# A change to a kernel

A Trainium2 kernel in Tile for eight cores. Each change is traced through the code before it is run; then its result is given, and at the end why.

## The reference

~~~python
import numpy as np
import jax
import jax.numpy as jnp
def _softmax(x, axis=-1):
    return jax.nn.softmax(x, axis=axis)
def _gelu(x):
    return jax.nn.gelu(x, approximate=True)
def _silu(x):
    return jax.nn.silu(x)
def _sigmoid(x):
    return jax.nn.sigmoid(x)
def _layernorm(x, axis=-1, eps=1e-05):
    m = jnp.mean(x, axis=axis, keepdims=True)
    v = jnp.var(x, axis=axis, keepdims=True)
    return (x - m) / jnp.sqrt(v + eps)
def _scatter_add(tgt, idx, src, axis=0):
    return tgt.at[idx].add(src)
def _segment_sum(src, seg, n):
    return jax.ops.segment_sum(src, seg, n)
kernel_name = 'mk_adj_resnorm_d2_adj_r2_f4ddbf'
def setup_float32(seed: int=0):
    np.random.seed(seed)
    _w = jnp.asarray
    def _rec_inputs():
        import jax
        import jax.numpy as jnp
        _gk = jax.random.key(0)
        x = -0.000125 + 0.9999 * jax.random.normal(jax.random.fold_in(_gk, 1), (128, 128, 128), jnp.float32)
        _a = jax.random.bernoulli(jax.random.fold_in(_gk, 2), 0.0625, (128, 128))
        _a = jnp.logical_or(_a, jnp.swapaxes(_a, -1, -2))
        _a = jnp.logical_or(_a, jnp.eye(128, dtype=bool))
        _af = _a.astype(jnp.float32)
        _af = _af * jax.random.uniform(jax.random.fold_in(_gk, 3), (128, 128), jnp.float32, 0.05, 0.000488281)
        adj = _af
        return (x, adj)
    x, adj = _rec_inputs()
    def _L0_gnn_setup():
        import jax, jax.numpy as jnp
        import numpy as np
        B, T, D, H = (64, 1024, 128, 128)
        MAX_SKIP = 4
        def _lstm_last(Wih, Whh, bih, bhh, xs):
            N, _, Hd = xs.shape
            bias = bih + bhh
            def step(carry, x_t):
                h, c = carry
                g = x_t @ Wih.T + h @ Whh.T + bias
                i, f, gg, o = jnp.split(g, 4, axis=-1)
                c = jax.nn.sigmoid(f) * c + jax.nn.sigmoid(i) * jnp.tanh(gg)
                h = jax.nn.sigmoid(o) * jnp.tanh(c)
                return ((h, c), None)
            init = (jnp.zeros((N, Hd), xs.dtype), jnp.zeros((N, Hd), xs.dtype))
            (h_last, _), _ = jax.lax.scan(step, init, jnp.swapaxes(xs, 0, 1))
            return h_last
        key = jax.random.key(0)
        ks = jax.random.split(key, 8)
        s = 0.05
        x = jax.random.normal(ks[0], (B, T, D), jnp.float32)
        adj = jax.random.uniform(ks[1], (T, T), jnp.float32) / T
        Wg0 = jax.random.normal(ks[2], (D, H), jnp.float32) * s
        bg0 = jnp.zeros((H,), jnp.float32)
        Wg1 = jax.random.normal(ks[3], (H, H), jnp.float32) * s
        bg1 = jnp.zeros((H,), jnp.float32)
        Wih = jax.random.normal(ks[4], (MAX_SKIP, 4 * H, H), jnp.float32) * s
        Whh = jax.random.normal(ks[5], (MAX_SKIP, 4 * H, H), jnp.float32) * s
        bih = jax.random.normal(ks[6], (MAX_SKIP, 4 * H), jnp.float32) * s
        bhh = jax.random.normal(ks[7], (MAX_SKIP, 4 * H), jnp.float32) * s
        return dict(x=x, adj=adj, Wg0=Wg0, bg0=bg0, Wg1=Wg1, bg1=bg1, Wih=Wih, Whh=Whh, bih=bih, bhh=bhh)
    _L0_gnn_all = _L0_gnn_setup()
    _L0_gnn_in = {k: v for k, v in _L0_gnn_all.items() if k in ('Wg0', 'bg0', 'Wg1', 'bg1', 'Wih', 'Whh', 'bih', 'bhh')}
    del _L0_gnn_all
    def _L1_gnn_setup():
        import jax, jax.numpy as jnp
        import numpy as np
        B, N, IN_DIM, OUT_DIM, H = (2, 2048, 128, 128, 4)
        HEAD_DIM = OUT_DIM // H
        EDGE_P = 0.01
        key = jax.random.key(0)
        k1, k2, k3 = jax.random.split(key, 3)
        h = jax.random.normal(k1, (B, N, IN_DIM), dtype=jnp.float32)
        W = jax.random.normal(k2, (IN_DIM, 3 * OUT_DIM), dtype=jnp.float32) / np.sqrt(IN_DIM)
        adj = (jax.random.uniform(k3, (N, N)) < EDGE_P).astype(jnp.float32)
        adj = jnp.maximum(adj, jnp.eye(N, dtype=jnp.float32))
        return {'h': h, 'W': W, 'adj': adj}
    _L1_gnn_all = _L1_gnn_setup()
    _L1_gnn_in = {k: v for k, v in _L1_gnn_all.items() if k in ('W',)}
    del _L1_gnn_all
    return {'x': x, 'adj': adj, 'L0_gnn_Wg0': _L0_gnn_in['Wg0'], 'L0_gnn_bg0': _L0_gnn_in['bg0'], 'L0_gnn_Wg1': _L0_gnn_in['Wg1'], 'L0_gnn_bg1': _L0_gnn_in['bg1'], 'L0_gnn_Wih': _L0_gnn_in['Wih'], 'L0_gnn_Whh': _L0_gnn_in['Whh'], 'L0_gnn_bih': _L0_gnn_in['bih'], 'L0_gnn_bhh': _L0_gnn_in['bhh'], 'L1_gnn_W': _L1_gnn_in['W']}
def reference_float32(x, adj, L0_gnn_Wg0, L0_gnn_bg0, L0_gnn_Wg1, L0_gnn_bg1, L0_gnn_Wih, L0_gnn_Whh, L0_gnn_bih, L0_gnn_bhh, L1_gnn_W):
    import jax
    import jax.numpy as jnp
    def _L0_gnn_ref(x, adj, Wg0, bg0, Wg1, bg1, Wih, Whh, bih, bhh):
        import jax, jax.numpy as jnp
        import numpy as np
        B, T, D, H = (64, 1024, 128, 128)
        MAX_SKIP = 4
        def _lstm_last(Wih, Whh, bih, bhh, xs):
            N, _, Hd = xs.shape
            bias = bih + bhh
            def step(carry, x_t):
                h, c = carry
                g = x_t @ Wih.T + h @ Whh.T + bias
                i, f, gg, o = jnp.split(g, 4, axis=-1)
                c = jax.nn.sigmoid(f) * c + jax.nn.sigmoid(i) * jnp.tanh(gg)
                h = jax.nn.sigmoid(o) * jnp.tanh(c)
                return ((h, c), None)
            init = (jnp.zeros((N, Hd), xs.dtype), jnp.zeros((N, Hd), xs.dtype))
            (h_last, _), _ = jax.lax.scan(step, init, jnp.swapaxes(xs, 0, 1))
            return h_last
        h = jax.nn.relu(jnp.einsum('ts,bsh->bth', adj, x @ Wg0 + bg0))
        h = jax.nn.relu(jnp.einsum('ts,bsh->bth', adj, h @ Wg1 + bg1))
        Bv, Tv, Hd = h.shape
        for p in range(1, MAX_SKIP + 1):
            nw = Tv // p
            wins = h[:, :nw * p, :].reshape(Bv * nw, p, Hd)
            last = _lstm_last(Wih[p - 1], Whh[p - 1], bih[p - 1], bhh[p - 1], wins)
            idx = jnp.arange(nw) * p + (p - 1)
            h = h.at[:, idx, :].set(last.reshape(Bv, nw, Hd))
        return h
    def _L1_gnn_ref(h, W, adj):
        import jax, jax.numpy as jnp
        import numpy as np
        B, N, IN_DIM, OUT_DIM, H = (2, 2048, 128, 128, 4)
        HEAD_DIM = OUT_DIM // H
        EDGE_P = 0.01
        Bn, Nn, _ = h.shape
        qkv = h @ W
        qkv = qkv.reshape(Bn, Nn, 3, H, HEAD_DIM).transpose(2, 0, 3, 1, 4)
        q, k, v = (qkv[0], qkv[1], qkv[2])
        mask = jnp.where(adj == 0, -jnp.inf, 0.0)
        scores = jnp.einsum('bhid,bhjd->bhij', q, k) / np.sqrt(HEAD_DIM) + mask
        attn = jax.nn.softmax(scores, axis=-1)
        out = jnp.einsum('bhij,bhjd->bhid', attn, v)
        return out.transpose(0, 2, 1, 3).reshape(Bn, Nn, OUT_DIM)
    x = _layernorm(x + _L0_gnn_ref(x, adj, L0_gnn_Wg0, L0_gnn_bg0, L0_gnn_Wg1, L0_gnn_bg1, L0_gnn_Wih, L0_gnn_Whh, L0_gnn_bih, L0_gnn_bhh), axis=-1)
    x = _layernorm(x + _L1_gnn_ref(x, L1_gnn_W, adj), axis=-1)
    return x
_drawn_inputs = setup_float32
def setup_float32(seed=0):
    import zlib
    import numpy as np
    out = dict(_drawn_inputs(seed))
    spreads = {'L0_gnn_bg0': (0.0, 0.8), 'L0_gnn_bg1': (0.0, 0.8)}
    factors = {'L0_gnn_Wg0': 8.0, 'L0_gnn_Wg1': 8.0, 'L0_gnn_Wih': 7.589, 'L0_gnn_Whh': 8.0}
    for name, (base, spread) in spreads.items():
        noise = np.random.default_rng([zlib.crc32(name.encode()), seed]).standard_normal(out[name].shape)
        drawn = base * np.exp(spread * noise) if base else spread * noise
        out[name] = jnp.asarray(drawn.astype(out[name].dtype))
    for name, factor in factors.items():
        out[name] = (out[name] * factor).astype(out[name].dtype)
    return out
def setup_inputs():
    return {k: jnp.asarray(v).astype(jnp.bfloat16) for k, v in setup_float32(0).items()}
def reference(**inputs):
    out = reference_float32(**{k: v.astype(jnp.float32) for k, v in inputs.items()})
    return jax.tree.map(lambda v: v.astype(jnp.bfloat16), out)
~~~

## The kernel

This version passes the check below. Parts that the changes do not touch are left out, as marked.

~~~python
from contextlib import ExitStack
import concourse.bass as bass
from concourse import mybir
from concourse.kernels.custom_comms.operand import get_peer_info
from concourse.libnrt import PhysicalAddress, logical_to_physical_core_id
from concourse.masks import make_identity
ACT = mybir.ActivationFunctionType
ALU = mybir.AluOpType
BF = mybir.dt.bfloat16
F32 = mybir.dt.float32
AX = mybir.AxisListType
# ... lines 12 to 39 stand in the diff
def c_act(n, sbuf=False, ptr=False):
    return 51 + 0.8333 * n + (42 if sbuf else 0) + (93 if ptr else 0)
def c_tt(n):
    return 69 + 0.52 * n
def c_dve(n):
    return 69 + 1.042 * n
def c_ts(n):
    return 69 + 0.26 * n
def c_pool_tt(n):
    return 145 + 1.9 * n
def c_pool_ts(n):
    return 160 + 0.8 * n
def c_pe(n):
    return PE_COL * max(64, n)
class Bank:
    def __init__(self, dt, size):
        self.dt, self.size = dt, size
        self.t = None
        self.first = None
        self.users = []
# ... lines 60 to 66 stand in the diff
        self.eng = None
class Plan:
    def __init__(self):
        self.ops = []
        self.writer = {}
# ... lines 72 to 80 stand in the diff
            self.readers.setdefault(k, []).append(o)
        for k in w:
            if k in self.writer:
                o.deps.add(self.writer[k])
# ... lines 85 to 96 left out
    def lat(self, a, b):
# ... lines 98 to 106 left out
    def order(self, nbanks, offset, tol):
        ops = self.ops
        inf = float("inf")
        for o in ops:
            o.ndeps, o.eng, o.est = len(o.deps), None, o.est0
            o.prio = offset.get(o.label, 0.0) - o.bl
            for b in o.banks:
                b.left = len(b.users)
        ready = [o for o in ops if o.ndeps == 0]
# ... lines 116 to 121 stand in the diff
            s2 = min(max(slots[i], slots[i + 1]) for i in range(0, nbanks, 2))
            for o in ready:
                t0 = o.est
                for b in o.banks:
                    if b.first is o:
# ... lines 127 to 133 stand in the diff
            pick = None
            for e, cands in best.items():
                m = min(c[0] for c in cands) + tol
                c = min((c for c in cands if c[0] <= m), key=lambda c: c[1:3])
                if pick is None or c[0] < pick[0]:
                    pick = c
# ... lines 140 to 145 stand in the diff
                        b.slot = min((i for i in range(nbanks) if slots[i] <= st + 0.01), key=lambda i: (slots[i ^ 1] < inf, -slots[i]))
                        slots[b.slot] = inf
                    else:
                        b.slot = max((i for i in range(0, nbanks, 2) if max(slots[i], slots[i + 1]) <= st + 0.01), key=lambda i: max(slots[i], slots[i + 1]))
# ... lines 150 to 162 left out
        return max(o.end for o in ops), sorted(ops, key=lambda o: (o.start, o.idx))
def core_of_rank(arm, r):
    return PhysicalAddress.from_phys(logical_to_physical_core_id(arm.logical - arm.logical % 8 + r, arm.node_id_4), node_id=arm.node_id_4)
def kernel(tc, ins, outs):
# ... lines 167 to 169 left out
    with ExitStack() as es:
        const = es.enter_context(tc.tile_pool(name="const", bufs=1))
        sb = es.enter_context(tc.tile_pool(name="sb", bufs=2))
        ps = es.enter_context(tc.tile_pool(name="ps", bufs=1, space=bass.MemoryType.PSUM))
        pl = Plan()
        ident = const.tile([128, 128], BF, name="ident")
# ... lines 176 to 199 left out
        b8 = const.tile([128, 4, 128], BF, name="b8")
# ... lines 201 to 208 left out
        wqkv = const.tile([128, 384], BF, name="wqkv")
# ... lines 210 to 214 left out
        xp = const.tile([128, 8, 2, 128], BF, name="xp")
# ... lines 216 to 218 left out
        wt = ps.tile([128, 256], F32, name="w", offset=6 * 2048)
        for _ in range(WARM):
# ... lines 221 to 228 stand in the diff
        for _ in range(2):
            nc.tensor.matmul(wt[:], idle[:, 0:128], idle[:], start=True, stop=True)
        nc.vector.tensor_copy(out=adjT[:], in_=pt0[:])
        selc = const.tile([128, 8], F32, name="selc")
        nc.vector.tensor_reduce(out=selc[:], in_=ident[:, :].rearrange("p (h c) -> p c h", h=4)[:, 0:8, :], axis=AX.X, op=ALU.max)
        sel = const.tile([128, 4, 128], BF, name="sel")
        nc.gpsimd.tensor_copy(out=sel[:], in_=selc[:, 0:4].unsqueeze(2).broadcast_to([128, 4, 128]))
# ... lines 236 to 252 stand in the diff
        def bc(ap, n):
            return ap.unsqueeze(1).broadcast_to([128, n, ap.shape[1]])
        evs = [const.tile([128, 8, 2 * 128], BF, name=f"ev{i}") for i in range(8)]
        def bank(dt=F32, size=1):
            return Bank(dt, size)
        def T(b):
            if b.t is None:
                b.t = ps.tile([128, 512 * b.size], b.dt, name="w", offset=b.slot * 2048)
            return b.t
        def eng_copy(e, out_, in_, mul=None):
            if e == "ACT":
                if mul is None:
                    nc.scalar.copy(out=out_, in_=in_)
                else:
                    nc.scalar.mul(out=out_, in_=in_, mul=mul)
            else:
                v = nc.vector if e == "DVE" else nc.gpsimd
                if mul is None:
                    v.tensor_copy(out=out_, in_=in_)
                else:
                    v.tensor_scalar(out=out_, in0=in_, scalar1=mul, scalar2=None, op0=ALU.mult)
        def mm(o, l, r, start, stop):
            nc.tensor.matmul(o, l, r, start=start, stop=stop, skip_group_check=True)
        def EV(n):
            return {"DVE": c_dve(n), "ACT": c_act(n)}
        def EVT(n):
            return {"DVE": c_tt(n), "ACT": c_act(n)}
        wT = {}
        def prep_w(p, nm):
            src = whh[:, p - 1] if nm == "hh" else (wih0[:, 0] if p == 0 else wih[:, p - 1])
# ... lines 283 to 285 left out
            def f1(e):
                for j in range(4):
                    nc.tensor.transpose(T(b)[:, j * 128:(j + 1) * 128], src[:, j, :], ident[:])
            def f2(e):
# ... lines 290 to 296 stand in the diff
            pl.op({"DVE": c_dve(512)} if p >= 1 else EV(512), f2, r=[b], w=[(nm, p)], banks=[b])
        def prep_b():
            b = bank()
# ... lines 300 to 306 stand in the diff
            kcol = const.tile([128, 4], F32, name="kcol")
            ext = const.tile([128, 1, 4, 128], BF, name="ext")
            nc.vector.tensor_tensor(kcol[:], ident[:, 0:4], ident[:, 4:8], op=ALU.add)
# ... lines 310 to 312 left out
        def prep_mask():
            adjpp = const.tile([128, 128], BF, name="adjpp")
            b = bank(BF)
            pl.op({"POOL": c_pool_ts(128)}, lambda e: nc.gpsimd.tensor_copy(out=adjpp[:].rearrange("p (two s) -> p two s", two=2), in_=adjp[:].rearrange("p (s two) -> p two s", two=2)),
                  r=["adjp"], w=["adjpp"])
            pl.op({"PE": c_pe(128)}, lambda e: nc.tensor.transpose(T(b)[:, 0:128], adjpp[:], ident[:]), r=["adjpp"], w=[b], banks=[b])
            def msk(o, i):
                nc.vector.tensor_scalar(out=o[:], in0=i, scalar1=0.0, scalar2=NEG, op0=ALU.is_equal, op1=ALU.mult)
# ... lines 321 to 326 stand in the diff
            W = NB * 128
            b1, b2, b3, b4 = (bank() for i in range(4))
            yT = sb.tile([128, W], BF, name=f"l0a{g}", tag=f"l0a{NB}", bufs=2)
            h1 = sb.tile([128, W], BF, name=f"l0b{g}", tag=f"l0b{NB}", bufs=2)
            zT = sb.tile([128, W], BF, name=f"l0c{g}", tag=f"l0c{NB}", bufs=2)
            hT = const.tile([128, NB, 128], BF, name=f"hT{g}")
            hTs[g] = hT
            def f1(e):
                for b in range(NB):
                    mm(T(b1)[:, b * 128:(b + 1) * 128], xg[:, b, :], adjT[:], b == 0, True)
            def f2(e):
# ... lines 338 to 340 left out
            def f3(e):
# ... lines 342 to 359 left out
        def lstm(g, p):
            hT = hTs[g]
            nw = 128 // p
# ... lines 363 to 369 stand in the diff
                if "t" not in d:
                    d["t"] = sb.tile([128, w], BF, name=f"{tag}{g}", tag=f"{tag}{g}", bufs=bufs)
                return d["t"]
            for s in range(p):
                last = s == p - 1
                gates = [k for k in GO if k != 1 or s > 0]
                xin = hT[:, :, s:nw * p:p]
                K = ("lg", g, p, s)
                lo = 1 - (s > 0)
                Lnx, tht, prt, hpt = ({} for _ in range(4))
                def L(a, b, d=Lcur):
                    return mk(d, "L", 640 * NB, 3)[:, a * N:b * N]
                def L5(d=Lcur):
                    return mk(d, "L", 640 * NB, 3)[:, 0:5 * N].rearrange("q (a n) -> q a n", a=5)
                def cd(d=Lnx):
                    return mk(d, "L", 640 * NB, 3)[:, 0:N]
                def th(d=tht):
                    return mk(d, "th", 128 * NB, 2)[:, 0:N]
                def pr(d=prt):
                    return mk(d, "pr", 128 * NB, 2)[:, 0:2 * N]
                def hp(d=hpt):
                    return mk(d, "hp", 64 * NB, 2)[:, 0:N]
# ... lines 392 to 400 stand in the diff
                def R(k, where=where):
                    b, c = where[k]
                    return T(b)[:, c:c + N]
                for b, d in regs:
# ... lines 405 to 417 stand in the diff
                              r=[("hT", g), ("ih", q)] + (["b8"] if merged else []) + ([("lg", g, p, s - 1, "gates")] if s else []), w=[b], banks=[b])
                    if s > 0:
                        def fh(e, ks=ks, R=R, hprev=hprev):
# ... lines 421 to 464 stand in the diff
                            nc.vector.scalar_tensor_tensor(cd(), pr()[:, 0:N], 0.5, pr()[:, N:2 * N], op0=ALU.mult, op1=ALU.add)
                        else:
                            nc.vector.tensor_tensor(cd(), pr()[:, 0:N], pr()[:, N:2 * N], op=ALU.add)
# ... lines 468 to 486 stand in the diff
            sk = [(key, "st", i) for i in range(n // 2)]
# ... lines 488 to 494 stand in the diff
                    m, r, c = st[:, b // 2, b % 2, 1:2], rs[:, b // 2, b % 2:b % 2 + 1], nb[:, b // 2, b % 2:b % 2 + 1]
                    if e == "ACT":
                        nc.scalar.activation(dst[:, b, :], u[:, b, :], ACT.Identity, scale=r, bias=c)
                    else:
                        v = nc.vector if e == "DVE" else nc.gpsimd
                        v.tensor_scalar(out=dst[:, b, :], in0=u[:, b, :], scalar1=m, scalar2=r, op0=ALU.subtract, op1=ALU.mult)
# ... lines 501 to 557 stand in the diff
                        r = slice(32 * h, 32 * h + 32)
# ... lines 559 to 578 stand in the diff
                    for j in range(2):
                        for h in range(4):
                            r = slice(32 * h, 32 * h + 32)
                            i = h % 2
                            o = T(S2[h // 2])[:, i * 512 + b * 128:i * 512 + (b + 1) * 128]
                            if j == 0:
# ... lines 585 to 603 stand in the diff
                        for h in range(4):
                            o = (par * 4 + h) * 33
                            for b2 in range(2):
                                b = pr * 2 + b2
                                c = b * 128 + par * 64
# ... lines 609 to 615 stand in the diff
                def fu(e, u2=u2, ao=ao, pr=pr):
# ... lines 617 to 625 stand in the diff
                        rank = arm.logical % 8
                        to = get_peer_info(arm.pa, core_of_rank(arm, 0))
                        cc.remote_dma(ev[:, rank, :], ob[:].rearrange("q b d -> q (b d)"), remote_sem=cc.sems[i],
                                      pid=to.peer_pid, routing_id=to.peer_routing_id, dma_engine_mask=to.peer_dma_mask)
                        if rank == 0:
                            inc = sum(get_peer_info(core_of_rank(arm, r), arm.pa).peer_dma_mask.bit_count() for r in range(8))
                            cc.wait_inc(cc.sems[i], inc, acquire=[ev[:]])
                            nc.sync.dma_start(out=ov[i], in_=ev[:])
# ... lines 634 to 636 left out
        pl.label = "l0 0"
        l0(0)
        pl.label = "prep"
# ... lines 640 to 648 left out
        pl.label = "mask"
        prep_mask()
        for g in range(NG):
# ... lines 652 to 663 stand in the diff
            with tc.manual_schedule():
                for o in seq:
                    o.fn(o.eng)
~~~

## The check

Each version is built for the chip and then run in the instruction-level simulator with its race detector on. The run must end, and the outputs must be finite and agree with the reference within bounds. A version can fail by a data race, a semaphore race, a deadlock, NaN or inf, wrong values, a read of memory that it has not written, or a refusal by the build. The simulator fills memory that was never written with NaN and refuses most reads of bytes that still belong to an earlier tile. Tile gives a tile its slot at its first write; tiles of one tag take their slots in the order in which the code first writes them, while other ready work may be reordered; a deadlock over slots is found when the kernel is built. The race detector takes semaphore waits and drains, with what follows from them, as order. Queue order serves between TensorE's matmuls and transposes, except in the row-tile case below; on another engine it does not order a compute instruction's write after an earlier compute instruction's read, whatever the distance. It also counts as data races, when nothing orders them, two engines on one PSUM bank and 32-partition quadrant, reads included; two matmuls from different row tiles of one tiling mode into one bank and quadrant; and two Pool instructions in which different Q7 cores both read or both write the same 16 partitions, the cores being counted from each operand's start partition. A wait on an engine's compute instruction covers its earlier compute instructions. Most reads of SBUF or PSUM bytes last written under another tensor's name are refused, padding included.

## Change 1, to the kernel above

~~~diff
--- before.py
+++ after.py
@@ -12,28 +12,31 @@
 NBS = (4, 4, 4, 4)
 NG = len(NBS)
 B0 = [sum(NBS[:g]) for g in range(NG)]
+TANH = ((3, 4),)
+UNITS = ((0, 0, 4), (1, 0, 4), (2, 0, 4), (3, 0, 4))
 NEG = -1.0e30
 EPS = 1e-5
 GROUPS = [list(range(8))]
-GO = (1, 0, 2, 3)
-POS = {1: 0, 0: 1, 2: 2, 3: 3}
+GO = (1, 0, 3, 2)
+POS = {1: 1, 0: 2, 3: 3, 2: 4}
 PE_COL = 0.515
 LAT = 150.0
 LAT_SAME = 128.0
 HOP = {('PE', 'ACT'): 197.0, ('PE', 'DVE'): 196.0, ('ACT', 'PE'): 163.0, ('DVE', 'PE'): 150.0, ('ACT', 'POOL'): 180.0, ('POOL', 'DVE'): 70.0,
        ('POOL', 'POOL'): 98.0, ('PE', 'PE'): 0.0, ('DVE', 'ACT'): 128.0, ('ACT', 'DVE'): 148.0, ('DVE', 'POOL'): 155.0, ('ACT', 'ACT'): 150.0, ('DVE', 'DVE'): 127.0, ('POOL', 'ACT'): 120.0}
 WARM = 12
+TABLE = 1283.0
 START = 2500.0
 LOADS = {("x", 0): 4100.0, "wg0": 4300.0, "bg0": 5000.0, "wg1": 4500.0, "bg1": 5200.0, ("w", "ih", 0): 4800.0, "b8": 5950.0, ("x", 1): 5950.0,
          ("w", "ih", 1): 7150.0, ("w", "ih", 2): 7150.0, ("w", "ih", 3): 7150.0, ("w", "hh", 1): 8350.0, ("w", "hh", 2): 8350.0,
          ("w", "hh", 3): 8350.0, ("x", 2): 9100.0, ("x", 3): 9800.0, "wqkv": 10100.0, "adjp": 10300.0, "xp": 11800.0}
-TOL = 41.8
+TOL = 0.0
 OFFSET = {
-    "attn 0": 503, "attn 1": 10603, "attn 2": 15874, "attn 3": 36297, "l0 0": -29284, "l0 1": -21156, "l0 2": -14571, "l0 3": 2442,
-    "lstm 0 1": -58920, "lstm 0 2": -6021, "lstm 0 3": 8114, "lstm 0 4": -28355, "lstm 1 1": 11690, "lstm 1 2": 3210, "lstm 1 3": -99056,
-    "lstm 1 4": -16371, "lstm 2 1": -59218, "lstm 2 2": 243736, "lstm 2 3": -7213, "lstm 2 4": 5269, "lstm 3 1": 21537, "lstm 3 2": 54392,
-    "lstm 3 3": -122743, "lstm 3 4": 9695, "mask": 101445, "norm 0": 243, "norm 1": -45132, "norm 2": -106980, "norm 3": 16154, "out 0": -41958,
-    "out 1": 28665, "out 2": -15664, "out 3": -43360, "prep": 6134, "prep 1": -171124, "prep 2": 4858, "prep 3": 1038,
+    "attn 0 0": -583969, "attn 1 1": -97325, "attn 2 2": -38096, "attn 3 3": -58355, "l0 0": -284952, "l0 1": -100085, "l0 2": -141070, "l0 3": 27645,
+    "lstm 0 1": -523096, "lstm 0 2": 135, "lstm 0 3": 16239, "lstm 0 4": -134506, "lstm 1 1": -152843, "lstm 1 2": 21141, "lstm 1 3": -246693,
+    "lstm 1 4": -131042, "lstm 2 1": -453528, "lstm 2 2": 435519, "lstm 2 3": 75845, "lstm 2 4": 59638, "lstm 3 1": -4599, "lstm 3 2": 25670,
+    "lstm 3 3": -428249, "lstm 3 4": -10096, "mask": 472693, "norm 0 0": -16700, "norm 1 1": 129278, "norm 2 2": -54970, "norm 3 3": -256116,
+    "out 0 0": 149656, "out 1 1": -12617, "out 2 2": 16215, "out 3 3": 214523, "prep": -2958, "prep 1": -389579, "prep 2": 206452, "prep 3": -129278,
 }
 def input_shard_spec():
     return {"x": (("core_a", "core_b", "hbm"), None, None)}
@@ -60,7 +63,7 @@
         self.slot = None
         self.left = 0
 class Op:
-    __slots__ = ("engs", "fn", "deps", "succ", "prio", "label", "bl", "banks", "ndeps", "est", "est0", "eng", "start", "end", "idx", "lat")
+    __slots__ = ("engs", "fn", "deps", "succ", "prio", "label", "bl", "banks", "ndeps", "est", "est0", "eng", "start", "end", "idx", "lat", "table")
     def __init__(self, engs, fn, label, est0):
         self.engs, self.fn, self.label, self.est0 = engs, fn, label, est0
         self.deps, self.succ, self.banks = set(), [], []
@@ -72,9 +75,9 @@
         self.readers = {}
         self.label = None
         self.arrive = {}
-    def op(self, engs, fn, r=(), w=(), banks=(), lat=None):
+    def op(self, engs, fn, r=(), w=(), banks=(), lat=None, table=0):
         o = Op(engs, fn, self.label, max([self.arrive.get(k, 0.0) for k in r], default=0.0))
-        o.idx, o.lat = len(self.ops), lat
+        o.idx, o.lat, o.table = len(self.ops), lat, table
         for k in r:
             if k in self.writer:
                 o.deps.add(self.writer[k])
@@ -116,6 +119,7 @@
         free = {"PE": START, "ACT": START, "DVE": START, "POOL": START, "DMA": 0.0}
         slots = [0.0] * nbanks
         done = 0
+        table = 1
         while ready:
             best = {}
             s1 = min(slots)
@@ -127,7 +131,8 @@
                         t0 = max(t0, s1 if b.size == 1 else s2)
                 if t0 == inf:
                     continue
-                fin, e, d = min((max(t0, free[e]) + d, e, d) for e, d in o.engs.items())
+                fin, e, d = min((max(t0, free[e]) + d + (TABLE if o.table not in (0, table) else 0.0), e, d) for e, d in o.engs.items())
+                d += TABLE if o.table not in (0, table) else 0.0
                 best.setdefault(e, []).append((fin - d, o.prio, o.idx, e, d, o))
             if not best:
                 return inf, None
@@ -140,6 +145,7 @@
             st, _, _, e, d, o = pick
             o.eng, o.start, o.end = e, st, st + d
             free[e] = o.end
+            table = o.table or table
             for b in o.banks:
                 if b.first is o:
                     if b.size == 1:
@@ -221,8 +227,8 @@
             nc.tensor.matmul(wt[:], idle[:, 0:128], idle[:], start=True, stop=True)
         ones = const.tile([128, 1], BF, name="ones")
         nc.vector.memset(ones[:], 1.0)
-        half = const.tile([128, 1], BF, name="half")
-        nc.vector.memset(half[:], 0.5)
+        first = const.tile([128, 1], BF, name="first")
+        nc.scalar.activation(first[:], ones[:], ACT.Sigmoid)
         adjT = const.tile([128, 128], BF, name="adjT")
         pt0 = ps.tile([128, 128], BF, name="w", offset=7 * 2048)
         nc.tensor.transpose(pt0[:], adj[:], ident[:])
@@ -236,17 +242,17 @@
         ind = const.tile([128, 4], BF, name="ind")
         for c, k in enumerate(GO):
             nc.vector.tensor_tensor(ind[:, c:c + 1], ident[:, k:k + 1], ident[:, k + 4:k + 5], op=ALU.add)
-        nc.vector.tensor_tensor(ind[:, 2:3], ind[:, 2:3], ind[:, 2:3], op=ALU.add)
-        gsc = const.tile([128, 512], BF, name="gsc")
+        nc.vector.tensor_tensor(ind[:, 3:4], ind[:, 3:4], ind[:, 3:4], op=ALU.add)
+        gsc = const.tile([128, 4], BF, name="gsc")
         nc.vector.memset(gsc[:], 1.0)
-        nc.vector.memset(gsc[:, 256:384], 2.0)
+        nc.vector.memset(gsc[:, 2:3], 2.0)
         nhalf = const.tile([128, 4], F32, name="nhalf")
         nc.gpsimd.memset(nhalf[:], -0.5)
         mask = const.tile([128, 128], BF, name="mask")
         maskT = const.tile([128, 128], BF, name="maskT")
-        mxs = [const.tile([128, 128], BF, name=f"mx{i}") for i in range(NG)]
-        vas = [const.tile([128, NBS[i] * 4, 33], BF, name=f"va{i}") for i in range(NG)]
-        for i in range(NG):
+        mxs = [const.tile([128, 128], BF, name=f"mx{i}") for i in range(len(UNITS))]
+        vas = [const.tile([128, UNITS[i][2] * 4, 33], BF, name=f"va{i}") for i in range(len(UNITS))]
+        for i in range(len(UNITS)):
             nc.gpsimd.memset(mxs[i][:], 0.0)
             nc.gpsimd.memset(vas[i][:, :, 32:33], 1.0)
         bcol = const.tile([128, 4], F32, name="bcol")
@@ -290,7 +296,7 @@
                 src_ = T(b)[:, 0:512].rearrange("i (j q) -> i q j", j=4)
                 dst = t[:].rearrange("i (q j) -> i q j", j=4)
                 if p >= 1:
-                    nc.vector.tensor_tensor(dst, src_, gsc[:].rearrange("i (q j) -> i q j", j=4), op=ALU.mult)
+                    nc.vector.tensor_tensor(dst, src_, bc(gsc[:], 128), op=ALU.mult)
                 else:
                     eng_copy(e, dst, src_)
             pl.op({"PE": 4 * c_pe(128)}, f1, r=[("w", nm, p)], w=[b], banks=[b])
@@ -300,7 +306,7 @@
             def f1(e):
                 for p in range(1):
                     for k in range(4):
-                        mm(T(b)[:, p * 4 + k:p * 4 + k + 1], ext[:, p, k, :], (ones if k == 2 else half)[:], p == 0 and k == 0, True)
+                        mm(T(b)[:, p * 4 + k:p * 4 + k + 1], ext[:, p, k, :], ones[:], p == 0 and k == 0, True)
             def f0(e):
                 for k in range(4):
                     nc.gpsimd.tensor_scalar(out=ext[:, :, k, :], in0=b8[:, 0:1, :], scalar1=kcol[:, k:k + 1], scalar2=None, op0=ALU.mult)
@@ -321,6 +327,10 @@
             pl.op({"DVE": 110}, lambda e: msk(mask, adjpp[:]), r=["adjpp"], w=["mask"])
             pl.op({"DVE": c_dve(128)}, lambda e: msk(maskT, T(b)[:, 0:128]), r=[b], w=["maskT"], banks=[b])
         hTs, ys = {}, {}
+        sforms = []
+        def sform():
+            sforms.append(("sigmoid", len(sforms)))
+            return sforms[-1]
         def l0(g):
             xg = xs[g]
             NB = NBS[g]
@@ -363,7 +373,7 @@
             NB = NBS[g]
             N = NB * nw
             q = p - 1
-            merged, stt = p >= 2, p >= 3
+            merged, stt = p >= 2, (g, p) in TANH
             TA = ACT.Tanh
             Lcur, hprev = {}, None
             def mk(d, tag, w, bufs):
@@ -392,9 +402,9 @@
                 if p == 1:
                     regs = [(bank(), {k: 0}) for k in gates]
                 elif p == 2:
-                    regs = [(bank(size=2), {0: 1, 2: 512 / N, 3: 512 / N + 1})] if s == 0 else [(bank(size=2), {1: 0, 0: 1, 2: 512 / N, 3: 512 / N + 1})]
+                    regs = [(bank(size=2), {k: POS[k] - 1 for k in gates})]
                 elif p == 3 and s > 0:
-                    regs = [(bank(size=2), {1: 0, 0: 1, 2: 512 / N, 3: 512 / N + 1})]
+                    regs = [(bank(size=2), {1: 0, 0: 1, 3: 2, 2: 512 / N})]
                 else:
                     regs = [(bank(), {k: i for i, k in enumerate(gates)})]
                 where = {k: (b, int(i * N + .5)) for b, d in regs for k, i in d.items()}
@@ -405,13 +415,9 @@
                     ks = list(d)
                     def fx(e, ks=ks, R=R, xin=xin, s=s, b=b):
                         if merged:
-                            if b.size == 2:
-                                for i in range(2):
-                                    a = 1 if i == 0 and s == 0 else 0
-                                    mm(T(b)[:, 512 * i + a * N:512 * i + 2 * N], b8[:, q, :], ind[:, 2 * i + a:2 * i + 2].unsqueeze(2).broadcast_to([128, 2 - a, N]), True, False)
-                            else:
-                                n = len(ks)
-                                mm(T(b)[:, 0:n * N], b8[:, q, :], ind[:, 4 - n:4].unsqueeze(2).broadcast_to([128, n, N]), True, False)
+                            runs = [(0, 0, 3), (512, 3, 4)] if p == 3 and s else ([(512 * i + (i == 0 and s == 0) * N, 2 * i + (i == 0 and s == 0), 2 * i + 2) for i in range(2)] if p == 2 else [(0, 4 - len(ks), 4)])
+                            for c, i, j in runs:
+                                mm(T(b)[:, c:c + (j - i) * N], b8[:, q, :], ind[:, i:j].unsqueeze(2).broadcast_to([128, j - i, N]), True, False)
                         for i, k in enumerate(ks):
                             mm(R(k), wT["ih", q][:, k * 128:(k + 1) * 128], xin, i == 0 and not merged, s == 0)
                     o = pl.op({"PE": len(ks) * (2 if merged else 1) * c_pe(N)}, fx,
@@ -421,44 +427,46 @@
                             for k in ks:
                                 mm(R(k), wT["hh", q][:, k * 128:(k + 1) * 128], hprev["t"][:, 0:N], False, True)
                         pl.op({"PE": len(ks) * c_pe(N)}, fh, r=[("h", g, p, s - 1), ("hh", q)], w=[b], banks=[b])
+                SG = ACT.Sigmoid
                 if merged:
                     b = regs[0][0]
                     n = len(gates)
-                    def fa(e, b=b, n=n, L=L):
-                        if b.size == 2 and n == 3:
-                            nc.scalar.activation(L(2, 5), T(b)[:, N:4 * N], TA, scale=0.5)
-                        elif b.size == 2:
-                            src = T(b)[:].rearrange("q (a n) -> q a n", a=2)[:, :, 0:2 * N]
-                            nc.scalar.activation(L(1, 5).rearrange("q (a n) -> q a n", a=2), src, TA, scale=0.5)
-                        else:
-                            nc.scalar.activation(L(5 - n, 5), T(b)[:, 0:n * N], TA, scale=0.5)
-                    pl.op({"ACT": c_act(n * N)}, fa, r=[b], w=[(K, "gates"), (K, "fi"), (K, "g"), (K, "o")], banks=[b])
-                else:
-                    for k in gates:
+                    g0 = where[gates[0]][1]
+                    def fa(e, b=b, n=n, g0=g0, L=L, a=5 - n, z=5):
+                        z = min(z, a + n)
+                        nc.scalar.activation(L(a, z), T(b)[:, g0:g0 + (z - a) * N], TA if stt else SG, scale=0.5 if stt else 1.0)
+                    def fg(e, L=L, R=R):
+                        nc.scalar.activation(L(4, 5), R(2), TA, scale=0.5)
+                    if stt and where[2][1] == g0 + (n - 1) * N:
+                        pl.op({"ACT": c_act(n * N)}, fa, r=[b], w=[(K, "gates"), (K, "fi"), (K, "g"), (K, "o")], banks=[b])
+                    else:
+                        pl.op({"ACT": c_act((n - 1) * N)}, lambda e, fa=fa: fa(e, z=4), r=[b], w=[(K, "fi"), (K, "o")] + ([] if stt else [sform()]), banks=[b], table=0 if stt else 1)
+                        pl.op({"ACT": c_act(N)}, fg, r=[b], w=[(K, "g"), (K, "gates")], banks=[b])
+                else:
+                    for k in (0, 2, 3):
                         def fa(e, k=k, L=L, R=R):
-                            c = POS[k] + 1
-                            nc.scalar.activation(L(c, c + 1), R(k), TA, scale=1.0 if k == 2 else 0.5, bias=bcol[:, q * 4 + k:q * 4 + k + 1])
-                        key = {0: "fi", 1: "f", 2: "g", 3: "o"}[k]
-                        pl.op({"ACT": c_act(N, ptr=True)}, fa, r=[where[k][0], "bcol"], w=[(K, key)] + ([(K, "gates")] if k == 3 else []), banks=[where[k][0]])
-                def fs(e, a, b, L=L):
-                    v = nc.vector if e == "DVE" else nc.gpsimd
-                    v.tensor_scalar(out=L(a, b), in0=L(a, b), scalar1=0.5, scalar2=0.5, op0=ALU.mult, op1=ALU.add)
-                pl.op({"DVE": c_ts(N), "POOL": c_pool_ts(N)}, lambda e, fs=fs: fs(e, 4, 5), r=[(K, "o")], w=[(K, "so")])
-                if not stt:
-                    a = 1 if s > 0 else 2
-                    pl.op({"DVE": c_ts((3 - a) * N)}, lambda e, a=a, fs=fs: fs(e, a, 3), r=[(K, "fi"), (K, "f")], w=[(K, "sfi")])
+                            nc.scalar.activation(L(POS[k], POS[k] + 1), R(k), TA if k == 2 else SG, bias=bcol[:, q * 4 + k:q * 4 + k + 1])
+                        key = {0: "fi", 2: "g", 3: "o"}[k]
+                        pl.op({"ACT": c_act(N, ptr=True)}, fa, r=[where[k][0], "bcol"], w=[(K, key)] + ([(K, "gates")] if k == 3 else []) + ([] if k == 2 else [sform()]),
+                              banks=[where[k][0]], table=0 if k == 2 else 1)
+                if stt:
+                    def fs(e, L=L):
+                        v = nc.vector if e == "DVE" else nc.gpsimd
+                        v.tensor_scalar(out=L(3, 4), in0=L(3, 4), scalar1=0.5, scalar2=0.5, op0=ALU.mult, op1=ALU.add)
+                    pl.op({"DVE": c_ts(N), "POOL": c_pool_ts(N)}, fs, r=[(K, "o")], w=[(K, "so")])
+                    def gate(o, t, v):
+                        nc.vector.scalar_tensor_tensor(o, t, 1.0, v, op0=ALU.add, op1=ALU.mult)
+                    ok, cost = (K, "so"), c_dve
+                else:
                     def gate(o, t, v):
                         nc.vector.tensor_tensor(o, t, v, op=ALU.mult)
-                    fik, cost = (K, "sfi"), c_tt
-                else:
-                    def gate(o, t, v):
-                        nc.vector.scalar_tensor_tensor(o, t, 1.0, v, op0=ALU.add, op1=ALU.mult)
-                    fik, cost = (K, "fi"), c_dve
+                    ok, cost = (K, "o"), c_tt
+                fik = (K, "fi")
                 if s == 0:
-                    pl.op({"DVE": cost(N)}, lambda e, cd=cd, L=L, gate=gate: gate(cd(), L(2, 3), L(3, 4)),
+                    pl.op({"DVE": cost(N)}, lambda e, cd=cd, L=L, gate=gate: gate(cd(), L(2, 3), L(4, 5)),
                           r=[fik, (K, "g")], w=[("c", g, p, s)])
                 else:
-                    pl.op({"DVE": cost(2 * N)}, lambda e, pr=pr, L5=L5, gate=gate: gate(pr().rearrange("q (a n) -> q a n", a=2), L5()[:, 1:3, :], L5()[:, 0:4:3, :]),
+                    pl.op({"DVE": cost(2 * N)}, lambda e, pr=pr, L5=L5, gate=gate: gate(pr().rearrange("q (a n) -> q a n", a=2), L5()[:, 1:3, :], L5()[:, 0:5:4, :]),
                           r=[fik, (K, "g"), ("c", g, p, s - 1)], w=[(K, "pr")])
                     def fc(e, pr=pr, cd=cd):
                         if stt:
@@ -468,19 +476,20 @@
                     pl.op({"DVE": cost(N)}, fc, r=[(K, "pr")], w=[("c", g, p, s)])
                 pl.op({"ACT": c_act(N, sbuf=True)}, lambda e, th=th, cd=cd: nc.scalar.activation(th(), cd(), TA, scale=0.5 if stt else 1.0), r=[("c", g, p, s)], w=[(K, "th")])
                 if not last:
-                    pl.op({"DVE": c_tt(N)}, lambda e, hp=hp, L=L, th=th: nc.vector.tensor_tensor(hp(), L(4, 5), th(), op=ALU.mult),
-                          r=[(K, "so"), (K, "th")], w=[("h", g, p, s)])
+                    pl.op({"DVE": c_tt(N)}, lambda e, hp=hp, L=L, th=th: nc.vector.tensor_tensor(hp(), L(3, 4), th(), op=ALU.mult),
+                          r=[ok, (K, "th")], w=[("h", g, p, s)])
                     hprev = hpt
                     Lcur = Lnx
                 else:
                     def fw(e, L=L, th=th):
-                        nc.vector.tensor_tensor(hT[:, :, p - 1:nw * p:p], L(4, 5).rearrange("q (b w) -> q b w", b=NB),
+                        nc.vector.tensor_tensor(hT[:, :, p - 1:nw * p:p], L(3, 4).rearrange("q (b w) -> q b w", b=NB),
                                                 th().rearrange("q (b w) -> q b w", b=NB), op=ALU.mult)
-                    pl.op({"DVE": c_tt(N) if p == 1 else c_dve(N)}, fw, r=[(K, "so"), (K, "th")], w=[("hT", g)])
+                    pl.op({"DVE": c_tt(N) if p == 1 else c_dve(N)}, fw, r=[ok, (K, "th")], w=[("hT", g)])
         def lnorm(key, u, n, ukey, dst, dkey):
-            st = sb.tile([128, n // 2, 2, 3], F32, name="st", tag=f"st{n}", bufs=4)
-            ve = sb.tile([128, n // 2, 2], F32, name="ve", tag=f"ve{n}", bufs=4)
-            rs = sb.tile([128, n // 2, 2], F32, name="rs", tag=f"rs{n}", bufs=4)
+            sfx = "_".join(str(c) for c in key)
+            st = const.tile([128, n // 2, 2, 3], F32, name=f"st{sfx}")
+            ve = const.tile([128, n // 2, 2], F32, name=f"ve{sfx}")
+            rs = const.tile([128, n // 2, 2], F32, name=f"rs{sfx}")
             for i in range(n // 2):
                 pl.op({"DVE": c_dve(256)}, lambda e, i=i: nc.vector.bn_stats(out=st[:, i].rearrange("q a c -> q (a c)"), in_=u[:, 2 * i:2 * i + 2, :].rearrange("q r d -> q d r")),
                       r=[ukey], w=[(key, "st", i)])
@@ -488,7 +497,7 @@
             pl.op({"POOL": 155}, lambda e: nc.gpsimd.tensor_scalar(out=ve[:], in0=st[:, :, :, 2], scalar1=1.0 / 128, scalar2=EPS, op0=ALU.mult, op1=ALU.add),
                   r=sk, w=[(key, "ve")])
             pl.op({"POOL": 345 + 160 * n}, lambda e: nc.gpsimd.tensor_tensor(rs[:].rearrange("q a r -> q (a r)"), ve[:].rearrange("q a r -> q (a r)"), nhalf[:, 0:n], op=ALU.pow), r=[(key, "ve")], w=[(key, "rs")])
-            nb = sb.tile([128, n // 2, 2], F32, name="nb", tag=f"nb{n}", bufs=4)
+            nb = const.tile([128, n // 2, 2], F32, name=f"nb{sfx}")
             pl.op({"DVE": 75}, lambda e: nc.vector.scalar_tensor_tensor(nb[:], st[:, :, :, 1], -1.0, rs[:], op0=ALU.mult, op1=ALU.mult), r=sk + [(key, "rs")], w=[(key, "nb")])
             for b in range(n):
                 def fa(e, b=b):
@@ -501,57 +510,57 @@
                 on_act = b >= n // 2
                 pl.op({"ACT": 387, "DVE": 223} if on_act else {"DVE": 223, "POOL": 763}, fa, r=[ukey, (key, "rs"), sk[b // 2]] + ([(key, "nb")] if on_act else []), w=[(dkey, b)])
         qks = {}
-        def l1a(g):
-            hT = hTs[g]
-            NB = NBS[g]
+        def l1a(k):
+            g, b0, NB = UNITS[k]
+            hT = hTs[g][:, b0:b0 + NB, :]
             W = NB * 128
-            P0 = B0[g] // 2
+            P0 = (B0[g] + b0) // 2
             b1, b2, bqk, bv = bank(BF), bank(BF), bank(size=2), bank()
-            u = sb.tile([128, NB, 128], BF, name=f"u{g}", tag=f"u{NB}", bufs=2)
-            y = const.tile([128, NB, 128], BF, name=f"y{g}")
-            ys[g] = y
-            yT = sb.tile([128, W], BF, name=f"yT{g}", tag=f"yT{NB}", bufs=2)
-            qk = const.tile([128, 2 * W], BF, name=f"qk{g}")
-            va = vas[g]
+            u = const.tile([128, NB, 128], BF, name=f"u{k}")
+            y = const.tile([128, NB, 128], BF, name=f"y{k}")
+            ys[k] = y
+            yT = const.tile([128, W], BF, name=f"yT{k}")
+            qk = const.tile([128, 2 * W], BF, name=f"qk{k}")
+            va = vas[k]
             def f1(e):
                 for i in range(NB):
                     nc.tensor.transpose(T(b1)[:, i * 128:(i + 1) * 128], hT[:, 2 * (i // 2):2 * (i // 2) + 2, i % 2:128:2], ident[:])
             pl.op({"PE": NB * c_pe(128)}, f1, r=[("hT", g)], w=[b1], banks=[b1])
             pl.op({"DVE": c_tt(W)}, lambda e: nc.vector.tensor_tensor(u[:].rearrange("q b d -> q (b d)"), T(b1)[:, 0:W], xp[:, P0:P0 + NB // 2].rearrange("q a c d -> q (a c d)"), op=ALU.add),
-                  r=[b1, "xp"], w=[("u", g)], banks=[b1])
-            lnorm(("ln1", g), u, NB, ("u", g), y, ("y", g))
+                  r=[b1, "xp"], w=[("u", k)], banks=[b1])
+            lnorm(("ln1", k), u, NB, ("u", k), y, ("y", k))
             def f2(e):
                 o = T(b2)[:, 0:W].rearrange("q (pr b two s) -> q pr b two s", pr=NB // 2, b=2, two=2)
                 for i in range(NB):
                     nc.tensor.transpose(o[:, i // 2, :, i % 2, :], y[:, i, :], ident[:])
-            pl.op({"PE": NB * c_pe(128)}, f2, r=[(("y", g), b) for b in range(NB)], w=[b2], banks=[b2])
-            pl.op(EVT(W), lambda e: eng_copy(e, yT[:], T(b2)[:, 0:W]), r=[b2], w=[("yT", g)], banks=[b2])
+            pl.op({"PE": NB * c_pe(128)}, f2, r=[(("y", k), b) for b in range(NB)], w=[b2], banks=[b2])
+            pl.op(EVT(W), lambda e: eng_copy(e, yT[:], T(b2)[:, 0:W]), r=[b2], w=[("yT", k)], banks=[b2])
             def fqk(e):
                 for i in range(2):
                     mm(T(bqk)[:, i * 512:i * 512 + W], wqkv[:, i * 128:(i + 1) * 128], yT[:], True, True)
-            pl.op({"PE": 2 * c_pe(W)}, fqk, r=[("yT", g), "wqkv"], w=[bqk], banks=[bqk])
-            pl.op(EV(2 * W), lambda e: eng_copy(e, qk[:].rearrange("q (a n) -> q a n", a=2), T(bqk)[:].rearrange("q (a n) -> q a n", a=2)[:, :, 0:W]), r=[bqk], w=[("qk", g)], banks=[bqk])
+            pl.op({"PE": 2 * c_pe(W)}, fqk, r=[("yT", k), "wqkv"], w=[bqk], banks=[bqk])
+            pl.op(EV(2 * W), lambda e: eng_copy(e, qk[:].rearrange("q (a n) -> q a n", a=2), T(bqk)[:].rearrange("q (a n) -> q a n", a=2)[:, :, 0:W]), r=[bqk], w=[("qk", k)], banks=[bqk])
             def f3(e):
                 for b in range(NB):
                     mm(T(bv)[:, b * 128:(b + 1) * 128], yT[:, b * 128:(b + 1) * 128], wqkv[:, 256:384], b == 0, True)
-            pl.op({"PE": NB * c_pe(128)}, f3, r=[("yT", g)], w=[bv], banks=[bv])
-            pl.op(EV(W), lambda e: eng_copy(e, va[:, :, 0:32], T(bv)[:, 0:W].rearrange("q (a c) -> q a c", c=32)), r=[bv], w=[("v", g)], banks=[bv])
-            qks[g] = (qk[:, 0:W], qk[:, W:2 * W], va)
+            pl.op({"PE": NB * c_pe(128)}, f3, r=[("yT", k)], w=[bv], banks=[bv])
+            pl.op(EV(W), lambda e: eng_copy(e, va[:, :, 0:32], T(bv)[:, 0:W].rearrange("q (a c) -> q a c", c=32)), r=[bv], w=[("v", k)], banks=[bv])
+            qks[k] = (qk[:, 0:W], qk[:, W:2 * W], va)
         ats = {}
-        def l1b(g):
-            qT, kT, va = qks[g]
-            mx = mxs[g]
-            NB = NBS[g]
+        def l1b(k):
+            qT, kT, va = qks[k]
+            mx = mxs[k]
+            NB = UNITS[k][2]
             W = NB * 128
-            nm = sb.tile([128, 128], BF, name=f"nm{g}", tag="nm", bufs=2)
-            at = sb.tile([128, 4, W], BF, name=f"at{g}", tag=f"at{NB}", bufs=2)
-            ats[g] = at
+            nm = const.tile([128, 128], BF, name=f"nm{k}")
+            at = const.tile([128, 4, W], BF, name=f"at{k}")
+            ats[k] = at
             S = [bank(size=2) for _ in range(2)]
             for hp in range(2):
                 def fm(e, S=S[hp]):
                     for i in range(2):
                         mm(T(S)[:, i * 512:i * 512 + W], ident[:], bc(mask[:], NB), True, False)
-                pl.op({"PE": 2 * c_pe(W)}, fm, r=[("qk", g), "mask"], w=[S[hp]], banks=[S[hp]])
+                pl.op({"PE": 2 * c_pe(W)}, fm, r=[("qk", k), "mask"], w=[S[hp]], banks=[S[hp]])
             def fs(e):
                 for b in range(NB):
                     for h in range(4):
@@ -559,20 +568,20 @@
                         c = slice(b * 128, (b + 1) * 128)
                         i = h % 2
                         mm(T(S[h // 2])[:, i * 512 + b * 128:i * 512 + (b + 1) * 128], qT[r, c], kT[r, c], False, True)
-            pl.op({"PE": NB * c_pe(128) + 100}, fs, r=[("qk", g)], w=S, banks=S)
+            pl.op({"PE": NB * c_pe(128) + 100}, fs, r=[("qk", k)], w=S, banks=S)
             for hp in range(2):
                 pl.op({"DVE": c_dve(2 * W)}, lambda e, S=S[hp], hp=hp: nc.vector.tensor_reduce(
                     out=mx[:].rearrange("q (h c) -> q h c", c=32)[:, 2 * hp:2 * hp + 2, 0:NB], in_=T(S)[:].rearrange("q (h n) -> q h n", h=2)[:, :, 0:W].rearrange("q h (b j) -> q h b j", b=NB), axis=AX.X, op=ALU.max),
-                    r=[S[hp]], w=[("mx", g, hp)], banks=[S[hp]])
+                    r=[S[hp]], w=[("mx", k, hp)], banks=[S[hp]])
             bm = bank(BF)
-            pl.op({"PE": c_pe(128)}, lambda e: nc.tensor.transpose(T(bm)[:, 0:128], mx[:], ident[:]), r=[("mx", g, h) for h in range(2)], w=[bm], banks=[bm])
-            pl.op({"DVE": c_tt(128), "ACT": c_act(128)}, lambda e: eng_copy(e, nm[:], T(bm)[:, 0:128], -1.0), r=[bm], w=[("nm", g)], banks=[bm])
+            pl.op({"PE": c_pe(128)}, lambda e: nc.tensor.transpose(T(bm)[:, 0:128], mx[:], ident[:]), r=[("mx", k, h) for h in range(2)], w=[bm], banks=[bm])
+            pl.op({"DVE": c_tt(128), "ACT": c_act(128)}, lambda e: eng_copy(e, nm[:], T(bm)[:, 0:128], -1.0), r=[bm], w=[("nm", k)], banks=[bm])
             S2 = [bank(size=2) for _ in range(2)]
             for hp in range(2):
                 def fm2(e, S=S2[hp]):
                     for i in range(2):
                         mm(T(S)[:, i * 512:i * 512 + W], ident[:], bc(maskT[:], NB), True, False)
-                pl.op({"PE": 2 * c_pe(W)}, fm2, r=[("mx", g, hp), "maskT"], w=[S2[hp]], banks=[S2[hp]])
+                pl.op({"PE": 2 * c_pe(W)}, fm2, r=[("mx", k, hp), "maskT"], w=[S2[hp]], banks=[S2[hp]])
             def ft(e):
                 for b in range(NB):
                     c = slice(b * 128, (b + 1) * 128)
@@ -585,19 +594,19 @@
                                 mm(o, kT[r, c], qT[r, c], False, False)
                             else:
                                 mm(o, sel[r, b, :], nm[r, :], False, True)
-            pl.op({"PE": 2 * NB * c_pe(128) + 100}, ft, r=[("nm", g), ("qk", g)], w=S2, banks=S2)
+            pl.op({"PE": 2 * NB * c_pe(128) + 100}, ft, r=[("nm", k), ("qk", k)], w=S2, banks=S2)
             for hp in range(2):
                 pl.op({"ACT": c_act(2 * W)}, lambda e, S=S2[hp], hp=hp: nc.scalar.activation(at[:, hp * 2:hp * 2 + 2, :], T(S)[:].rearrange("q (h n) -> q h n", h=2)[:, :, 0:W], ACT.Exp, scale=32.0 ** -0.5),
-                      r=[S2[hp]], w=[("at", g, hp)], banks=[S2[hp]])
-        def l1c(g):
-            at, y = ats[g], ys[g]
-            va = qks[g][2]
-            for pr in range(NBS[g] // 2):
-                key = ("ln2", g, pr)
-                ao = sb.tile([128, 8, 32], BF, name=f"ao{g}{pr}", tag="ao", bufs=2)
-                u2 = sb.tile([128, 2, 128], BF, name=f"u2{g}{pr}", tag="u2", bufs=3)
-                ob = sb.tile([128, 2, 128], BF, name=f"ob{g}{pr}", tag="ob", bufs=4)
-                rc = sb.tile([128, 8, 1], F32, name=f"rc{g}{pr}", tag="rc", bufs=3)
+                      r=[S2[hp]] + sforms, w=[("at", k, hp)], banks=[S2[hp]], table=2)
+        def l1c(k):
+            at, y = ats[k], ys[k]
+            va = qks[k][2]
+            for pr in range(UNITS[k][2] // 2):
+                key = ("ln2", k, pr)
+                ao = const.tile([128, 8, 32], BF, name=f"ao{k}{pr}")
+                u2 = const.tile([128, 2, 128], BF, name=f"u2{k}{pr}")
+                ob = const.tile([128, 2, 128], BF, name=f"ob{k}{pr}")
+                rc = const.tile([128, 8, 1], F32, name=f"rc{k}{pr}")
                 po = bank()
                 def f1(e, po=po, pr=pr):
                     for par in range(2):
@@ -609,7 +618,7 @@
                                 mm(T(po)[64 * b2:64 * b2 + 64, o:o + 33], at[:, h, c:c + 64], va[:, b * 4 + h, :], par == 0 and h == 0, True)
                 def pov(po=po):
                     return T(po)[:, 0:264].rearrange("q (a c) -> q a c", c=33)
-                pl.op({"PE": 16 * 25}, f1, r=[("at", g, 0), ("at", g, 1), ("v", g)], w=[po], banks=[po])
+                pl.op({"PE": 16 * 25}, f1, r=[("at", k, 0), ("at", k, 1), ("v", k)], w=[po], banks=[po])
                 pl.op({"DVE": c_dve(8) + 30}, lambda e, pov=pov, rc=rc: nc.vector.reciprocal(rc[:], pov()[:, :, 32:33]), r=[po], w=[(key, "rc")], banks=[po])
                 pl.op({"DVE": c_dve(256)}, lambda e, pov=pov, rc=rc, ao=ao: nc.vector.tensor_tensor(ao[:], pov()[:, :, 0:32], rc[:].broadcast_to([128, 8, 32]), op=ALU.mult),
                       r=[po, (key, "rc")], w=[(key, "ao")], banks=[po])
@@ -617,9 +626,9 @@
                     v = nc.vector if e == "DVE" else nc.gpsimd
                     v.tensor_tensor(u2[:].rearrange("q b d -> q (b d)"), ao[:].rearrange("q a c -> q (a c)"),
                                     y[:, pr * 2:pr * 2 + 2, :].rearrange("q b d -> q (b d)"), op=ALU.add)
-                pl.op({"DVE": c_tt(256), "POOL": c_pool_tt(256)}, fu, r=[(key, "ao"), (("y", g), pr * 2), (("y", g), pr * 2 + 1)], w=[(key, "u2")])
+                pl.op({"DVE": c_tt(256), "POOL": c_pool_tt(256)}, fu, r=[(key, "ao"), (("y", k), pr * 2), (("y", k), pr * 2 + 1)], w=[(key, "u2")])
                 lnorm(key, u2, 2, (key, "u2"), ob, (key, "ob"))
-                def fsend(e, ob=ob, i=B0[g] // 2 + pr):
+                def fsend(e, ob=ob, i=(B0[UNITS[k][0]] + UNITS[k][1]) // 2 + pr):
                     ev = evs[i]
                     ov = out[:, :, :].rearrange("(r pr b) (s two) d -> pr (b s) r (two d)", r=8, b=2, two=2)
                     for arm in tc.SwitchCoreId([mybir.EngineType.Pool, mybir.EngineType.SP], n=128):
@@ -652,12 +661,15 @@
             for p in range(1, 5):
                 pl.label = f"lstm {g} {p}"
                 lstm(g, p)
-            pl.label = f"norm {g}"
-            l1a(g)
-            pl.label = f"attn {g}"
-            l1b(g)
-            pl.label = f"out {g}"
-            l1c(g)
+        for g in range(NG):
+            for k, un in enumerate(UNITS):
+                if un[0] == g:
+                    pl.label = f"norm {g} {k}"
+                    l1a(k)
+                    pl.label = f"attn {g} {k}"
+                    l1b(k)
+                    pl.label = f"out {g} {k}"
+                    l1c(k)
         pl.levels()
         _, seq = pl.order(8, OFFSET, TOL)
         with tc.collective(replica_groups=GROUPS, shared_outs=[e[:] for e in evs], sems=8) as cc:
~~~

### Trace

1. The hunks, in order.
   - Constants: `GO` becomes (1,0,3,2), `POS` becomes f=1, i=2, o=3, g=4. `TANH`, `UNITS`, new offsets and `TOL` are set.
   - Planner: a `table` field and its cost. This only alters order, engine choice and the banks' slots.
   - `half` goes, `first` comes.
   - `ind[:, 3:4]` is doubled in place of column 2.
   - `gsc` shrinks from [128,512] to [128,4].
   - `mxs`/`vas` are counted by unit.
   - `prep_w` multiplies by `bc(gsc[:], 128)`.
   - `prep_b` uses `ones` for all gates.
   - `lstm`: PSUM regions, bias runs, Sigmoid for most gates, slots of L.
   - `lnorm`, `l1a`, `l1b`, `l1c`: `sb` tiles move to `const`, keyed by unit. Exp reads `sforms`.
   - The norm, attention and output loops run after all LSTMs.

2. L's layout for s > 0. The slots are c 0, f 1, i 2, o 3, g 4. The products take `L5()[:, 1:3, :]` and `L5()[:, 0:5:4, :]`, which is (f,i) times slots 0 and 4, (c,g). At s = 0, `gate(cd(), L(2, 3), L(4, 5))` is i times g. The output gate is `L(3, 4)` in `hp` and `fw`. The reorder is consistent.

3. Regions and bias runs.
   - p = 2: N = 256. At s = 0 the columns are i 256, o 512, g 768, and the runs give (256, ind 1:2), (512, ind 2:4). `fa` with a = 2, z = 4 reads 256..767 into slots 2 and 3. At s = 1, f starts at 0 and the runs are (0, 0:2), (512, 2:4).
   - p = 3: N = 168. At s = 0 there is one bank with i 0, o 168, g 336, and the run (0, 1:4). At s = 1 and s = 2 the columns are f 0, i 168, o 336, g 512, with runs (0, 0:3) and (512, 3:4), 504 and 168 columns. Neither crosses a bank.
   - p = 4: N = 128, four gates fill 512 columns. For group 3 `where[2][1]` is 384 = 0 + 3·128, so one tanh covers all. At s = 0 it is 256 = 2·128, again one tanh, into `L(2, 5)`.

   Every matmul stays inside one 2 KiB bank, and the ScalarE read over two banks at p = 2 is allowed: the Trainium skill's page "Advanced Engine Details and Errata" states that one instruction may read multiple PSUM banks.

4. p = 1. `bcol` is now bih + bhh in full, by `ones`. The gates use Sigmoid or Tanh with scale 1.0 and that bias. Weights with index 0 go through `eng_copy`, not through `gsc`. The functions match the reference.

5. For (3,4) the tanh form carries doubled c: (ti+1)·g = 2·σ(i)·g, and 0.5·(tf+1)·2c = 2·σ(f)·c. `th` takes scale 0.5. This agrees, provided that gate 2's preactivation arrives doubled.

6. Does it arrive doubled? All later p use `nc.scalar.activation(L(4, 5), R(2), TA, scale=0.5)`, or `fa` with scale 0.5. tanh(z) needs 2z in `R(2)`. The bias side is `ind[:, 3:4]` doubled, and `GO[3]` is 2, so the bias of g is doubled. The weight side depends on `gsc`.

   The write is `nc.vector.tensor_tensor(dst, src_, bc(gsc[:], 128), op=ALU.mult)`. `dst` is `t[:].rearrange("i (q j) -> i q j", j=4)`, so element (q, j) is column 4q + j of t. `bc` unsqueezes axis 1 and broadcasts to [128, 128, 4], so the factor at (q, j) is gsc[j]. With `nc.vector.memset(gsc[:, 2:3], 2.0)` the factor is 2 for j = 2 and 1 otherwise.
   - First q = 0: columns 0, 1, 2, 3 get 1, 1, 2, 1.
   - Middle q = 64: columns 256..259 get 1, 1, 2, 1.
   - Last q = 127: columns 508..511 get 1, 1, 2, 1.

   The earlier factor was gsc[4q + j], which is 2 exactly on columns 256..383.

7. Which columns are gate 2? The matmuls read `wT["ih", q][:, k * 128:(k + 1) * 128]`, and `hh` alike, unchanged. Gate 2 is columns 256..383, that is q = 64..95 with every j. So j is not the gate here: it is the low two bits of the weight row, and the transposed block j goes out to stride 4. The lines that define `t` are left out, yet both the multiply and the matmul slices address columns of that weight tile. The earlier doubling of 256..383, with tanh(z/2) for the rest, fits k as a contiguous block of 128.

   Now hidden unit n with n mod 4 = 2 has doubled weights in all four gates, and the other three quarters have undoubled weights in g.

8. Effect for p = 2, 3 and 4, both `ih` and `hh`.
   - For n mod 4 ≠ 2: g becomes tanh(z/2 + b) instead of tanh(z + b), z being the weight part; the bias alone is right. f, i and o are right.
   - For n mod 4 = 2: g is right, but f, i and o become σ(2z + b).

   Example: z = 1, b = 0 gives tanh 0.46 where 0.76 is due. For a gate, σ(2) = 0.88 stands where 0.73 is due. The setup multiplies Wih by 7.589 and Whh by 8, so z is often of order one and more. The states feed h rewritten at every second, third and fourth step, then the residual norm of x with spread about one. Errors of 0.1 to 0.3 on many elements remain after the layernorm, well above bf16 rounding, and the values stay finite.

9. Is the multiply itself legal? One PSUM input and one SBUF input with a zero step on the middle axis; output in SBUF. `gsc` is fully set by memset before column 2 is overwritten. No build fault there.

10. `first` reads `ones` after its memset, with the order made by Tile. `half` has no printed user left.

11. Space and slots: `st`, `ve`, `rs`, `nb`, `u`, `yT`, `at`, `nm`, `ao`, `u2`, `ob`, `rc` become const tiles with distinct names, e.g. `stln1_0`, `stln2_0_1`. `at` is 4 · 512 · 2 = 4096 bytes, four tiles in place of two slots, 8 KiB more; the others are smaller. The total cannot be formed from the printed lines. Single-use const tiles remove slot reuse, so they add no slot cycle.

12. Exp's added reads `[S2[hp]] + sforms`: `l1b` is now called after every `lstm`, so the list is complete, and no Sigmoid op reads an attention result. No cycle arises in the plan. Bank slots are reused only after the planner's last user, and Tile adds the waits.

13. Weighing. Race, slot, region and build questions show no fault in the printed lines. The scale in `prep_w` is wrong on every schedule: the factor follows 4q + j while the gates follow blocks of 128 columns. The forecast is a run that ends with finite outputs that disagree with the reference.

Verdict before the run: it gives wrong values (chance of passing: 4 in 100).

### Result

The version gave wrong values.

~~~text
AssertionError: relative error 1.050632e-01 > 2e-2
assert 0.10506324049532484 < 0.02
~~~

## Trying a fix

Steps 6 to 8 found it: `gsc[:, 2:3]` doubles columns 4q + 2 instead of gate 2's 256..383, which likely yields 0.105 against 2e-2. The repair makes the factor follow q: 2 for q = 64..95, broadcast over j.

~~~diff
--- before.py
+++ after.py
@@ -244,7 +244,7 @@
             nc.vector.tensor_tensor(ind[:, c:c + 1], ident[:, k:k + 1], ident[:, k + 4:k + 5], op=ALU.add)
         nc.vector.tensor_tensor(ind[:, 3:4], ind[:, 3:4], ind[:, 3:4], op=ALU.add)
-        gsc = const.tile([128, 4], BF, name="gsc")
+        gsc = const.tile([128, 128], BF, name="gsc")
         nc.vector.memset(gsc[:], 1.0)
-        nc.vector.memset(gsc[:, 2:3], 2.0)
+        nc.vector.memset(gsc[:, 64:96], 2.0)
         nhalf = const.tile([128, 4], F32, name="nhalf")
         nc.gpsimd.memset(nhalf[:], -0.5)
@@ -297,5 +297,5 @@
                 dst = t[:].rearrange("i (q j) -> i q j", j=4)
                 if p >= 1:
-                    nc.vector.tensor_tensor(dst, src_, bc(gsc[:], 128), op=ALU.mult)
+                    nc.vector.tensor_tensor(dst, src_, gsc[:].unsqueeze(2).broadcast_to([128, 128, 4]), op=ALU.mult)
                 else:
                     eng_copy(e, dst, src_)
~~~

The factor at (q, j) becomes gsc[q], so columns 4·64 to 4·95 + 3, that is 256..383, are doubled in both `ih` and `hh`, matching the doubled bias. `gsc` takes 256 bytes per partition instead of 8, below the earlier 1024. All operands keep shape [128, 128, 4], and no order changes. The remaining risk is a second value fault hidden by the first; the printed regions, runs and gate slots show none. Chance of passing: 93 in 100.

The patched version passed the check.

The pass confirms the cure: doubling now falls on gate 2's columns alone, in `ih` and `hh`, and no second value fault shows at the check's bound. No order is added. The two hunks were run together, and the patched version was not run on a chip. It gives up the four-column `gsc`, keeping a broadcast from 128 columns; the earlier [128, 512] tile with its elementwise multiply would also serve.

## Why change 1 failed

The deciding rule is the code's index arithmetic: a factor broadcast over one axis of a rearranged view varies only along the other, and that axis must be the one that the matmuls' slices `k * 128:(k + 1) * 128` separate. Before the change, `gsc` was as wide as the weight tile and viewed by the same `(q j)` pattern, so the two agreed. A chip running the failing version would compute the same wrong products (not run).

The trace in hindsight. Step 13's "the factor follows 4q + j" is a slip: by step 6 the new factor follows j alone, and 4q + j is the weight column. Steps 6 and 7 decide the case and hold.

Step 7 rested on the left-out lines that define `t`, as it said; the pass with the factor laid along q bears its reading out. Step 8's "Errors of 0.1 to 0.3 on many elements" was an estimate of single elements, which the single relative error in the message does not test.

Step 12's bank reuse also rested on left-out planner lines. The patched version differs from the failing one only in `gsc` and its multiply, so its pass settles, for the simulator and within the check's bounds, the doubts in steps 2 to 5 and 10 to 12. Step 9's legality question is settled by the failing run itself, which was built and ended.

To carry over. When a full-width scale tile is shrunk to a broadcast, write out for the first, a middle and the last column which axis of the rearranged view the factor varies along, and compare that with the column slices the later matmuls use for each gate.
